# Process-layer top-k selection: equality test and mask sum moved from Pool to the Vector engine, with the first pair's ScalarE evacuation rescheduled

A Trainium2 kernel in raw Bass, reviewed for correctness before it was run.

## The reference

~~~python
import numpy as np
import jax
import jax.numpy as jnp
def _softmax(x, axis=-1):
    return jax.nn.softmax(x, axis=axis)
def _gelu(x):
    return jax.nn.gelu(x, approximate=True)
def _silu(x):
    return jax.nn.silu(x)
def _sigmoid(x):
    return jax.nn.sigmoid(x)
def _layernorm(x, axis=-1, eps=1e-05):
    m = jnp.mean(x, axis=axis, keepdims=True)
    v = jnp.var(x, axis=axis, keepdims=True)
    return (x - m) / jnp.sqrt(v + eps)
def _scatter_add(tgt, idx, src, axis=0):
    return tgt.at[idx].add(src)
def _segment_sum(src, seg, n):
    return jax.ops.segment_sum(src, seg, n)
kernel_name = 'mk_vit_tower_d1_tok_img512_r4_ce720e'
def setup_inputs(seed: int=0):
    np.random.seed(seed)
    _w = jnp.asarray
    def _rec_inputs():
        import jax
        import jax.numpy as jnp
        _rk = jax.random.key(seed)
        x = -0.000222058 + 0.999998 * jax.random.normal(jax.random.fold_in(_rk, 1), (32, 3, 64, 64), jnp.float32)
        return x
    x = _rec_inputs()
    def _L0_tok_setup():
        import jax, jax.numpy as jnp
        import numpy as np
        IMG, P, C, D = (64, 16, 3, 128)
        NP = (IMG // P) ** 2
        PD = P * P * C
        key = jax.random.key(seed)
        k1, k2, k3 = jax.random.split(key, 3)
        x = jax.random.normal(k1, (128, C, IMG, IMG), dtype=jnp.float32)
        W = jax.random.normal(k2, (D, PD), dtype=jnp.float32) * (1.0 / np.sqrt(PD))
        b = jax.random.normal(k3, (D,), dtype=jnp.float32) * 0.01
        return {'x': x, 'W': W, 'b': b}
    _L0_tok_all = _L0_tok_setup()
    _L0_tok_in = {k: v for k, v in _L0_tok_all.items() if k in ('W', 'b')}
    del _L0_tok_all
    def _L0_attn_setup():
        import jax, jax.numpy as jnp
        import numpy as np
        D_MODEL = 128
        N = 64
        L_MAX = 512
        BATCH = 8
        DT = 0.1
        def _compute_kernel(L_param, P_left, P_right, B, C, log_dt):
            I = jnp.eye(N, dtype=L_param.dtype)
            L_mat = I * jnp.exp(L_param)[:, None, :]
            P = jnp.einsum('dnk,dkm->dnm', P_left, P_right)
            A = -L_mat + P
            dt = jnp.exp(log_dt)
            A = A * dt[..., None]
            Bd = B * dt
            M = I - A / 2
            dA = jnp.linalg.solve(M, I + A / 2)
            dB = jnp.linalg.solve(M, Bd[..., None])[..., 0]
            def step(state, _):
                k_t = jnp.einsum('dn,dn->d', C, state)
                new_state = jnp.einsum('dnm,dm->dn', dA, state)
                return (new_state, k_t)
            _, k = jax.lax.scan(step, dB, None, length=L_MAX)
            return k.T
        key = jax.random.key(seed)
        ks = jax.random.split(key, 6)
        x = jax.random.normal(ks[0], (BATCH, L_MAX, D_MODEL), dtype=jnp.float32)
        L_param = jnp.full((D_MODEL, N), 0.5, dtype=jnp.float32)
        P_left = 0.01 * jax.random.normal(ks[1], (D_MODEL, N, 2), dtype=jnp.float32)
        P_right = 0.01 * jax.random.normal(ks[2], (D_MODEL, 2, N), dtype=jnp.float32)
        B = jax.random.normal(ks[3], (D_MODEL, N), dtype=jnp.float32) / np.sqrt(N).astype(np.float32)
        C = jax.random.normal(ks[4], (D_MODEL, N), dtype=jnp.float32) / np.sqrt(N).astype(np.float32)
        D = jnp.ones((D_MODEL,), dtype=jnp.float32)
        log_dt = jnp.log(DT * jnp.ones((D_MODEL, 1), dtype=jnp.float32))
        return {'x': x, 'L_param': L_param, 'P_left': P_left, 'P_right': P_right, 'B': B, 'C': C, 'D': D, 'log_dt': log_dt}
    _L0_attn_all = _L0_attn_setup()
    _L0_attn_in = {k: v for k, v in _L0_attn_all.items() if k in ('L_param', 'P_left', 'P_right', 'B', 'C', 'D', 'log_dt')}
    del _L0_attn_all
    def _L0_ffn_setup():
        import jax, jax.numpy as jnp
        import numpy as np
        K_INPUT, K_PROCESS, K_OUTPUT = (64, 128, 64)
        def _gelu(x):
            return jax.nn.gelu(x, approximate=False)
        key = jax.random.key(seed)
        ks = jax.random.split(key, 6)
        d_model, n_in, n_proc, n_out, d_pv = (128, 512, 256, 512, 64)
        B, S = (2, 256)
        def xavier(k, shape):
            std = (2.0 / (shape[0] + shape[1])) ** 0.5
            return jax.random.normal(k, shape, dtype=jnp.float32) * std
        return {'x': jax.random.normal(ks[0], (B, S, d_model), dtype=jnp.float32), 'input_patterns': xavier(ks[1], (n_in, d_model)), 'process_input_weights': xavier(ks[2], (n_proc, n_in)), 'process_values': xavier(ks[3], (n_proc, d_pv)), 'output_input_weights': xavier(ks[4], (n_out, d_pv)), 'output_patterns': xavier(ks[5], (n_out, d_model))}
    _L0_ffn_all = _L0_ffn_setup()
    _L0_ffn_in = {k: v for k, v in _L0_ffn_all.items() if k in ('input_patterns', 'process_input_weights', 'process_values', 'output_input_weights', 'output_patterns')}
    del _L0_ffn_all
    return {'x': x, 'L0_tok_W': _L0_tok_in['W'], 'L0_tok_b': _L0_tok_in['b'], 'L0_attn_L_param': _L0_attn_in['L_param'], 'L0_attn_P_left': _L0_attn_in['P_left'], 'L0_attn_P_right': _L0_attn_in['P_right'], 'L0_attn_B': _L0_attn_in['B'], 'L0_attn_C': _L0_attn_in['C'], 'L0_attn_D': _L0_attn_in['D'], 'L0_attn_log_dt': _L0_attn_in['log_dt'], 'L0_ffn_input_patterns': _L0_ffn_in['input_patterns'], 'L0_ffn_process_input_weights': _L0_ffn_in['process_input_weights'], 'L0_ffn_process_values': _L0_ffn_in['process_values'], 'L0_ffn_output_input_weights': _L0_ffn_in['output_input_weights'], 'L0_ffn_output_patterns': _L0_ffn_in['output_patterns']}
def reference(x, L0_tok_W, L0_tok_b, L0_attn_L_param, L0_attn_P_left, L0_attn_P_right, L0_attn_B, L0_attn_C, L0_attn_D, L0_attn_log_dt, L0_ffn_input_patterns, L0_ffn_process_input_weights, L0_ffn_process_values, L0_ffn_output_input_weights, L0_ffn_output_patterns):
    import jax
    import jax.numpy as jnp
    def _L0_tok_ref(x, W, b):
        import jax, jax.numpy as jnp
        import numpy as np
        IMG, P, C, D = (64, 16, 3, 128)
        NP = (IMG // P) ** 2
        PD = P * P * C
        B, c, H, Wd = x.shape
        xp = x.reshape(B, c, H // P, P, Wd // P, P)
        xp = xp.transpose(0, 2, 4, 1, 3, 5).reshape(B, NP, c * P * P)
        return jnp.einsum('bnk,dk->bnd', xp, W) + b
    def _L0_attn_ref(x, L_param, P_left, P_right, B, C, D, log_dt):
        import jax, jax.numpy as jnp
        import numpy as np
        D_MODEL = 128
        N = 64
        L_MAX = 512
        BATCH = 8
        DT = 0.1
        def _compute_kernel(L_param, P_left, P_right, B, C, log_dt):
            I = jnp.eye(N, dtype=L_param.dtype)
            L_mat = I * jnp.exp(L_param)[:, None, :]
            P = jnp.einsum('dnk,dkm->dnm', P_left, P_right)
            A = -L_mat + P
            dt = jnp.exp(log_dt)
            A = A * dt[..., None]
            Bd = B * dt
            M = I - A / 2
            dA = jnp.linalg.solve(M, I + A / 2)
            dB = jnp.linalg.solve(M, Bd[..., None])[..., 0]
            def step(state, _):
                k_t = jnp.einsum('dn,dn->d', C, state)
                new_state = jnp.einsum('dnm,dm->dn', dA, state)
                return (new_state, k_t)
            _, k = jax.lax.scan(step, dB, None, length=L_MAX)
            return k.T
        batch, L, _ = x.shape
        xt = jnp.transpose(x, (0, 2, 1))
        kernel = _compute_kernel(L_param, P_left, P_right, B, C, log_dt)
        n_fft = 2 * L_MAX
        kf = jnp.fft.rfft(kernel, n=n_fft)
        xf = jnp.fft.rfft(xt, n=n_fft)
        y = jnp.fft.irfft(xf * kf, n=n_fft)[..., :L]
        y = y + D[None, :, None] * xt
        return jnp.transpose(y, (0, 2, 1))
    def _L0_ffn_ref(x, input_patterns, process_input_weights, process_values, output_input_weights, output_patterns):
        import jax, jax.numpy as jnp
        import numpy as np
        K_INPUT, K_PROCESS, K_OUTPUT = (64, 128, 64)
        def _gelu(x):
            return jax.nn.gelu(x, approximate=False)
        B, S, d_model = x.shape
        n_in = input_patterns.shape[0]
        input_acts = _gelu(jnp.einsum('bsd,nd->bsn', x, input_patterns))
        top_in_acts, top_in_idx = jax.lax.top_k(input_acts, K_INPUT)
        bi = jnp.arange(B)[:, None, None]
        si = jnp.arange(S)[None, :, None]
        input_repr = jnp.zeros((B, S, n_in), dtype=x.dtype).at[bi, si, top_in_idx].set(top_in_acts)
        process_acts = _gelu(jnp.einsum('bsn,pn->bsp', input_repr, process_input_weights))
        top_p_acts, top_p_idx = jax.lax.top_k(process_acts, K_PROCESS)
        sel_values = process_values[top_p_idx]
        p_weights = jax.nn.softmax(top_p_acts, axis=-1)
        agg_value = jnp.einsum('bsk,bskd->bsd', p_weights, sel_values)
        output_acts = _gelu(jnp.einsum('bsd,od->bso', agg_value, output_input_weights))
        top_o_acts, top_o_idx = jax.lax.top_k(output_acts, K_OUTPUT)
        sel_patterns = output_patterns[top_o_idx]
        out = jnp.einsum('bsk,bskm->bsm', top_o_acts, sel_patterns)
        return out
    h = _L0_tok_ref(x, L0_tok_W, L0_tok_b)
    h = h + _L0_attn_ref(_layernorm(h, axis=-1), L0_attn_L_param, L0_attn_P_left, L0_attn_P_right, L0_attn_B, L0_attn_C, L0_attn_D, L0_attn_log_dt)
    h = h + _L0_ffn_ref(_layernorm(h, axis=-1), L0_ffn_input_patterns, L0_ffn_process_input_weights, L0_ffn_process_values, L0_ffn_output_input_weights, L0_ffn_output_patterns)
    return h
_drawn_inputs = setup_inputs
def setup_inputs(seed=0):
    import zlib
    import numpy as np
    out = dict(_drawn_inputs(seed))
    spreads = {'L0_attn_L_param': (0.5, 0.6),
     'L0_attn_D': (1.0, 0.2),
     'L0_attn_log_dt': (-2.3025851249694824, 0.6)}
    factors = {'L0_tok_b': 5.655,
     'L0_attn_P_left': 8.0,
     'L0_attn_P_right': 8.0,
     'L0_attn_B': 5.643,
     'L0_attn_C': 6.662,
     'L0_ffn_input_patterns': 8.0,
     'L0_ffn_process_input_weights': 8.0,
     'L0_ffn_process_values': 8.0,
     'L0_ffn_output_input_weights': 8.0,
     'L0_ffn_output_patterns': 8.0}
    for name, (base, spread) in spreads.items():
        noise = np.random.default_rng([zlib.crc32(name.encode()), seed]).standard_normal(out[name].shape)
        drawn = base * np.exp(spread * noise) if base else spread * noise
        out[name] = jnp.asarray(drawn.astype(out[name].dtype))
    for name, factor in factors.items():
        out[name] = (out[name] * factor).astype(out[name].dtype)
    return out
~~~

## The kernel before

This version passed the check below.

Parts that the change does not touch are left out, as marked.

~~~python
import concourse.bass as bass
from concourse import mybir
from contextlib import ExitStack
FP32 = mybir.dt.float32
ALU = mybir.AluOpType
ACT = mybir.ActivationFunctionType
AX = mybir.AxisListType
P = 128
BATCH = 32
PATCHES = 16
TOK = BATCH * PATCHES
TILES = TOK // P
IMGS = P // PATCHES
KC = 6
XG = 3
STATE = 64
TAPS = PATCHES
HALF = TAPS // 2
N_IN, N_PROC, N_OUT, D_PV = 512, 256, 512, 64
K_IN, K_PROC, K_OUT = 64, 128, 64
EPS = 1e-5
GAUSS_MEAN = 0.3989
DENSITY_OUT = 0.2059
AIM_OUT, AIM_PROC = 53, 118
START_OUT = (2.95, 3.1)
STEP_OUT, STEP_PROC = 0.9, 0.85
TINY = 1e-30
PARTS_OUT, PARTS_PROC = 8, 4
RANKS = 24
LOW = -3.0e38
PICKED = -1.0e38
C_L, C_PL, C_PR, C_B, C_C = 0, STATE, 3 * STATE, 5 * STATE, 6 * STATE
C_D, C_DT = 7 * STATE, 7 * STATE + 1
C_TB = C_DT + 1
SSM_COLS = 7 * STATE + 3
NORM1_AT = (2, 4)
DVE_DIAG = 12
WARM_NORM = 4
WARM_LAYER = (22, 8, 12, 8, 8, 10, 12)
FIRST_TAPS = 4
WARM = 10
# ... lines 42 to 65 left out
def build(nc, x_t, w_t, ssm, ip_t, piw_t, pv, oiw_t, op, out):
    ctx = ExitStack()
    with ctx:
        def sb(name, shape, dtype=FP32):
            return ctx.enter_context(nc.sbuf_tensor(name, shape, dtype))
        def pb(name, shape):
            return ctx.enter_context(nc.psum_tensor(name, shape, FP32))
        def sem(name):
            return ctx.enter_context(nc.semaphore(name))
# ... lines 75 to 162 left out
        rank = sb("rank", [P, 3 * TILES])
        thr = sb("thr", [P, 3 * TILES])
        after = sb("after", [P, 3 * TILES])
        pick_a = sb("pick_a", [P, TILES, RANKS])
        pick_b = sb("pick_b", [P, TILES, RANKS])
        above2 = sb("above2", [P, TILES, N_PROC])
        equal2 = sb("equal2", [P, TILES, N_PROC])
        order2 = sb("order2", [P, TILES, N_PROC])
        tied2 = sb("tied2", [P, TILES, N_PROC])
        mask2 = sb("mask2", [P, TILES, N_PROC])
        n_above2 = sb("n_above2", [P, TILES])
        proofs = sb("proofs", [P, 8, TILES])
# ... lines 175 to 201 left out
        s_tap = sem("s_tap")
        s_late_tap = sem("s_late_tap")
        s_diag = sem("s_diag")
        s_late_diag = sem("s_late_diag")
        s_opened = sem("s_opened")
        s_warm, s_warmed = sem("s_warm"), sem("s_warmed")
        s_h = sem("s_h")
        s_ht = sem("s_ht")
        s_htok = sem("s_htok")
        s_hsq, s_std1 = sem("s_hsq"), sem("s_std1")
        s_ipc_z, s_ipc = sem("s_ipc_z"), sem("s_ipc")
        s_var, s_rstd = sem("s_var"), sem("s_rstd")
        s_xn, s_xnp, s_xnt = sem("s_xn"), sem("s_xnp"), sem("s_xnt")
        s_conv = sem("s_conv")
        s_h2 = sem("s_h2")
        s_h2tok = sem("s_h2tok")
        s_z1, s_g1 = sem("s_z1"), sem("s_g1")
        s_guess = [[sem(f"s_guess{s}{n}") for n in range(3)] for s in range(3)]
        s_started = sem("s_started")
        s_rank = sem("s_rank")
        s_below = sem("s_below")
        s_thr = sem("s_thr")
        s_equal = sem("s_equal")
        s_tied = sem("s_tied")
        s_mask = sem("s_mask")
        s_dve_count = [sem(f"s_dve_count{n}") for n in range(3)]
        s_count = [[sem(f"s_count{s}{n}") for n in range(3)] for s in range(3)]
        s_bad = sem("s_bad")
        s_nbad = sem("s_nbad")
        s_redo = sem("s_redo")
        fast, general = Layer(sem, "fast"), Layer(sem, "general")
        STEP = (STEP_OUT, STEP_PROC, STEP_OUT)
        WIDTH = (N_IN, N_PROC, N_OUT)
        PAIRS = ((0, 1), (2, 3))
        def on_dve(s, t):
            return s == 0 and t == 1
        def guess_at(s, n, t):
            j = s * TILES + t
            return guess[:, n, j:j + 1] if n < 2 else ranked[:, j, 0:1]
        def count_there(eng, s, n, t):
            if on_dve(s, t):
                eng.wait_ge(s_dve_count[n], 1)
            else:
                eng.wait_ge(s_count[s][n], t + 1 - (s == 0 and t > 1))
        vr = par[:, C_PR:C_PR + 2 * STATE].rearrange("p (i n) -> p i n", i=2)
        pl = par[:, C_PL:C_PL + 2 * STATE].rearrange("p (i n) -> p i n", i=2)
# ... lines 248 to 269 left out
        def _(pool):
            G = nc.gpsimd
# ... lines 272 to 276 left out
            G.iota(iota[:, :], pattern=[[1, RANKS]], base=0, channel_multiplier=0,
                   allow_small_or_imprecise_dtypes=True).then_inc(s_const, 1)
            pool.wait_ge(s_zeroed, 1)
            G.affine_select(out=ident[:, :], in_=ident[:, :], compare_op=ALU.not_equal, fill=1.0,
                            base=0, pattern=[[-1, P]], channel_multiplier=1).then_inc(s_const, 1)
            pool.wait_ge(s_const, 5)
            G.tensor_scalar(centre[:, :], ident[:, :], -1.0 / P, None, ALU.add).then_inc(s_const, 1)
            def norm1_std(n):
                rows = slice(2 * n, 2 * n + 2)
                pool.wait_ge(s_hsq, 2 * n + 2)
                G.tensor_scalar(var1[:, rows], hsq[:, rows], 1.0 / P, EPS, ALU.mult, ALU.add).then_inc(s_pool, 1)
                pool.wait_ge(s_pool, n + 1)
                G.tensor_tensor(rstd1[:, rows], var1[:, rows], minus_half[:, 0:2], ALU.pow).then_inc(s_std1, 1)
            pool.wait_ge(s_ig, 2)
            for i in range(2):
                G.tensor_tensor(yv[:, i, :], vr[:, i, :], ig[:, :], ALU.mult).then_inc(s_y, 1)
            G.tensor_tensor(a_diag[:, :], g_minus[:, :], ig[:, :], ALU.mult).then_inc(s_y, 1)
            pool.wait_ge(s_y, 3)
            G.tensor_tensor(decayed_y[:, :], a_diag[:, :], par[:, C_C:C_C + STATE], ALU.mult).then_inc(s_decayed_y, 1)
            for k in range(HALF):
                pool.wait_ge(s_state, k + 1)
                if k < HALF - 1:
                    G.tensor_tensor(decayed_x[:, :], a_diag[:, :], states[:, k, :], ALU.mult).then_inc(s_decayed_x, 1)
                if k:
                    pool.wait_ge(s_adjoint, k)
                    G.tensor_tensor(decayed_y[:, :], a_diag[:, :], adjoint[:, (k - 1) % 2, :],
                                    ALU.mult).then_inc(s_decayed_y, 1)
# ... lines 304 to 306 left out
            for n in range(2):
                pool.wait_ge(s_var, n + 1)
                G.tensor_tensor(rstd[:, 2 * n:2 * n + 2], vare[:, 2 * n:2 * n + 2], minus_half[:, 0:2],
                                ALU.pow).then_inc(s_rstd, 1)
            def prepare(s, t):
                j = s * TILES + t
                width, density, aim = WIDTH[s], (0.3989 if s == 1 else DENSITY_OUT), (AIM_PROC if s == 1 else AIM_OUT)
                rate = STEP[s] / (2.0 * width * GAUSS_MEAN * width * density)
                if on_dve(s, t):
                    tiles, factor, shift = slice(j, j + 1), 2 * rate, -2 * aim * rate
                elif on_dve(s, t + 1):
                    tiles, factor, shift = slice(j, j + 1), -rate, (width - 2 * aim) * rate
                else:
                    tiles, factor, shift = slice(j, j + 2), -rate, (width - 2 * aim) * rate
                G.tensor_scalar(slope[:, tiles], gsum[:, tiles], factor, 0.0, ALU.mult, ALU.add).then_inc(s_pool, 1)
                G.tensor_scalar(base[:, tiles], gsum[:, tiles], shift, 0.0, ALU.mult, ALU.add).then_inc(s_pool, 1)
            def first_guess(s, a_done, pair):
                for t in pair:
                    pool.wait_ge(a_done, t + 1)
                    if s != 1:
                        j = s * TILES + t
                        G.tensor_scalar(guess[:, 0, j:j + 1], gsum[:, j:j + 1], START_OUT[s // 2] / WIDTH[s], 0.0,
                                        ALU.mult, ALU.add).then_inc(s_guess[s][0], 1)
                prepare(s, pair[0])
                if on_dve(s, pair[1]):
                    prepare(s, pair[1])
                pool.wait_ge(s_pool, 4 + 2 * (2 * s + pair[0] // 2 + 1))
            def correct(s, n, pair):
                rows = slice(s * TILES + pair[0], s * TILES + pair[1] + 1)
                if s != 1 or n:
                    pool.wait_ge(s_guess[s][n], (pair[1] + 1) * (2 if s == 1 else 1))
                old = tiny[:, 0:1].broadcast_to([P, 2]) if s == 1 and n == 0 else guess[:, n, rows]
                G.tensor_tensor(start[:, n, rows], base[:, rows], old, ALU.add).then_inc(s_started, 1)
                pool.wait_ge(s_started, 2 * (2 * s + pair[0] // 2) + n + 1)
                for t in pair:
                    j = s * TILES + t
                    count_there(pool, s, n, t)
                    G.tensor_scalar(guess_at(s, n + 1, t), counted[:, j, n:n + 1], slope[:, j:j + 1],
                                    start[:, n, j:j + 1], ALU.mult, ALU.add).then_inc(s_guess[s][n + 1], 1)
                    if s == 1:
                        pool.wait_ge(s_guess[s][n + 1], 2 * t + 1)
                        G.tensor_scalar(guess_at(s, n + 1, t), guess_at(s, n + 1, t), TINY, None,
                                        ALU.max).then_inc(s_guess[s][n + 1], 1)
            def rank_of_kth(s, pair):
                k = K_PROC if s == 1 else K_OUT
                for t in pair:
                    count_there(pool, s, 2, t)
                for t in pair:
                    j = s * TILES + t
                    if on_dve(s, t):
                        tiles, factor, shift = slice(j, j + 1), -1.0, float(k)
                    elif on_dve(s, t + 1):
                        tiles, factor, shift = slice(j, j + 1), 0.5, k - WIDTH[s] / 2.0
                    elif t == pair[0]:
                        tiles, factor, shift = slice(j, j + 2), 0.5, k - WIDTH[s] / 2.0
                    else:
                        continue
                    last = G.tensor_scalar(rank[:, tiles], counted[:, tiles, 2], factor, shift, ALU.mult, ALU.add)
                last.then_inc(s_rank, 1)
            def equal_to_threshold(pair):
                for t in pair:
                    pool.wait_ge(s_thr, t + 1)
                    G.tensor_scalar(equal2[:, t, :], g2[:, t, :], thr[:, TILES + t:TILES + t + 1], None,
                                    ALU.is_equal).then_inc(s_equal, 1)
            def mask_of_picked(t):
                pool.wait_ge(s_tied, t // 2 + 1)
                G.tensor_tensor(mask2[:, t, :], tied2[:, t, :], above2[:, t, :], ALU.add).then_inc(s_mask, 1)
            first, second = PAIRS
            for pair in PAIRS:
                first_guess(0, s_g1, pair)
                for n in range(2):
                    correct(0, n, pair)
                rank_of_kth(0, pair)
            for t in second:
                G.tensor_tensor(below[:, t, :], sign_out[:, t % 2, :], g1[:, t, :], ALU.mult).then_inc(s_below, 1)
            first_guess(1, fast.a_proc, first)
            for n in range(2):
                correct(1, n, first)
            rank_of_kth(1, first)
            equal_to_threshold(first)
            first_guess(1, fast.a_proc, second)
            correct(1, 0, second)
            mask_of_picked(first[1])
            correct(1, 1, second)
            rank_of_kth(1, second)
            equal_to_threshold(second)
            mask_of_picked(second[1])
            for pair in PAIRS:
                first_guess(2, fast.a_out, pair)
                for n in range(2):
                    correct(2, n, pair)
                rank_of_kth(2, pair)
        @block.scalar
        def _(act):
            A = nc.scalar
            act.dma_start(wt[:, :, :], w_t).then_inc(s_w, 16)
            act.wait_ge(s_par, 16)
            A.activation(el[:, :], par[:, C_L:C_L + STATE], ACT.Exp).then_inc(s_exp, 1)
            A.activation(dt[:, :], par[:, C_DT:C_DT + 1], ACT.Exp).then_inc(s_exp, 1)
            act.wait_ge(s_const, 6)
            A.activation(gelu_junk[:, :], tiny[:, :], ACT.Gelu).then_inc(s_gelu_table, 1)
            def diagonal(k, value):
                A.activation(tap_diag[:, k, :], ident[:, :], ACT.Copy, scale=value).then_inc(s_diag, 1)
            def tap(k):
                act.wait_ge(s_cs, k + 1)
                A.activation(csum[:, :], cs[:, k, :], ACT.Identity, accum_out=taps[:, k:k + 1]).then_inc(s_tap, 1)
                value = taps[:, k:k + 1]
                if k == 0:
# ... lines 415 to 419 left out
                diagonal(k, value)
            for n, pair in enumerate(PAIRS):
                act.wait_ge(s_h, n + 1)
                A.activation(h_t[:, n * 2 * P:(n + 1) * 2 * P], ps_a[n][:, 0:2 * P], ACT.Identity,
                             bias=par[:, C_TB:C_TB + 1]).then_inc(s_ht, 1)
                act.wait_ge(s_htok, n + 1)
                for t in pair:
                    A.activation(norm_junk[:, t, :], ps_t[n][:, t % 2, :], ACT.Square,
                                 accum_out=hsq[:, t:t + 1]).then_inc(s_hsq, 1)
            for n, pair in enumerate(PAIRS):
                if n == 0:
                    tap(0)
# ... lines 432 to 447 left out
            def count(s, n, t, src):
                j = s * TILES + t
                if s == 1 and n == 0:
                    at = tiny[:, 0:1]
                else:
                    act.wait_ge(s_guess[s][n], 2 * (t + 1) if s == 1 else t + 1)
                    at = guess_at(s, n, t)
                if n == 0 and t >= 2 and not on_dve(s, t - 2):
# ... lines 456 to 460 left out
                A.activation(sign_out[:, t % 2, 0:WIDTH[s]], src[:, t, :], ACT.Sign, scale=-1.0, bias=at,
                             accum_out=counted[:, j, n:n + 1]).then_inc(s_count[s][n], 1)
            def move_in(run, t):
                act.wait_ge(run.picked_in_t, t + 1)
                A.activation(rt[:, t % 2, :], ps_t[t % 2][:, :, :], ACT.Copy).then_inc(run.in_t, 1)
            def gelu_proc(run, t):
                act.wait_ge(run.z_proc, t + 1)
                j = TILES + t
                A.activation(g2[:, t, :], ps_q[t % 2][:, 0:N_PROC], ACT.Gelu,
                             accum_out=gsum[:, j:j + 1]).then_inc(run.a_proc, 1)
            def exp_proc(run, t):
                act.wait_ge(run.top_proc, t + 1)
                A.mul(neg_max[:, t:t + 1], top8[:, t, 0:1], -1.0).then_inc(run.neg_max, 1)
                act.wait_ge(run.neg_max, t + 1)
                A.activation(e2[:, t, :], g2[:, t, :], ACT.Exp, bias=neg_max[:, t:t + 1]).then_inc(run.exp_proc, 1)
            def move_weights(run, t):
                act.wait_ge(run.weights_t, t + 1)
# ... lines 478 to 486 left out
                             accum_out=gsum[:, j:j + 1]).then_inc(run.a_out, 1)
            def move_out(run, t):
                act.wait_ge(run.picked_out_t, t + 1)
                A.activation(rt3[:, :, t * P:(t + 1) * P], ps_t[t % 2][:, :, :], ACT.Copy).then_inc(run.out_t, 1)
            def gelu_in(t):
                act.wait_ge(s_z1, t + 1)
                act.wait_ge(s_rstd, t // 2 + 1)
                A.activation(g1[:, t, :], ps_z[t % 2][:, :], ACT.Gelu, scale=rstd[:, t:t + 1],
                             accum_out=gsum[:, t:t + 1]).then_inc(s_g1, 1)
            gelu_in(0)
            gelu_in(1)
            act.wait_ge(s_g1, 1)
            count(0, 0, 0, g1)
            gelu_in(2)
            count(0, 1, 0, g1)
            gelu_in(3)
            count(0, 2, 0, g1)
            act.wait_ge(s_g1, TILES)
            for n in range(3):
                for t in PAIRS[1]:
                    count(0, n, t, g1)
                if n == 1:
                    for t in PAIRS[0]:
                        move_in(fast, t)
            first, second = PAIRS
            def counts(s, n, pair, src, src_ready):
                for t in pair:
                    if n == 0:
                        act.wait_ge(src_ready, t + 1)
                    count(s, n, t, src)
            def aggregate(run, pair):
                for t in pair:
                    move_weights(run, t)
                for t in pair:
                    move_agg(run, t)
                for t in pair:
                    gelu_out(run, t)
            for t in first:
                gelu_proc(fast, t)
            counts(1, 0, first, g2, fast.a_proc)
            for t in first:
                count(1, 1, t, g2)
                move_in(fast, t + 2)
            counts(1, 2, first, g2, fast.a_proc)
            for t in second:
                gelu_proc(fast, t)
            counts(1, 0, second, g2, fast.a_proc)
            for t in first:
                exp_proc(fast, t)
            counts(1, 1, second, g2, fast.a_proc)
            for t in second:
                exp_proc(fast, t)
            for t in first:
                move_weights(fast, t)
            act.wait_ge(s_gelu_table, 1)
            A.activation(gelu_junk[:, :], tiny[:, :], ACT.Gelu).then_inc(s_gelu_table, 1)
            counts(1, 2, second, g2, fast.a_proc)
            for t in first:
                move_agg(fast, t)
            for t in first:
                gelu_out(fast, t)
            for n in range(2):
                counts(2, n, first, g3, fast.a_out)
            for t in second:
                move_weights(fast, t)
            counts(2, 2, first, g3, fast.a_out)
            for t in second:
                move_agg(fast, t)
            for t in second:
                gelu_out(fast, t)
            counts(2, 0, second, g3, fast.a_out)
            counts(2, 1, second, g3, fast.a_out)
            for t in first:
                move_out(fast, t)
            counts(2, 2, second, g3, fast.a_out)
            for t in second:
                move_out(fast, t)
            act.wait_ge(s_redo, 1)
            with act.If(act.value_load(redo[0:1, 0:1]) != 0):
                for pair in PAIRS:
                    for t in pair:
                        move_in(general, t)
                    for t in pair:
                        gelu_proc(general, t)
                for t in range(TILES):
                    exp_proc(general, t)
                for pair in PAIRS:
                    aggregate(general, pair)
                for t in range(TILES):
                    move_out(general, t)
        @block.vector
        def _(dve):
            V = nc.vector
# ... lines 580 to 590 left out
            dve.wait_ge(s_exp, 2)
            n = step(V.tensor_scalar(hdt[:, :], dt[:, :], 0.5, None, ALU.mult))
            after_step(n)
            n = step(V.tensor_scalar(g[:, :], el[:, :], hdt[:, 0:1], None, ALU.mult))
            after_step(n)
            n = step(V.tensor_scalar(g_plus[:, :], g[:, :], 1.0, None, ALU.add))
            V.tensor_scalar(g_minus[:, :], g[:, :], -1.0, 1.0, ALU.mult, ALU.add).then_inc(s_ig, 1)
            after_step(n)
            V.reciprocal(ig[:, :], g_plus[:, :]).then_inc(s_ig, 1)
# ... lines 600 to 643 left out
            V.scalar_tensor_tensor(out=states[:, 0, :], in0=xf[:, 1, :], scalar=half_bdot[:, 1:2],
                                   in1=half_x[:, :], op0=ALU.mult, op1=ALU.add).then_inc(s_state, 1)
            dve.wait_ge(s_y, 3)
            for k in range(HALF):
# ... lines 648 to 654 left out
                if more_x:
                    after_step(done_x)
                    dve.wait_ge(s_decayed_x, k + 1)
                    half_x_at = step(V.scalar_tensor_tensor(out=half_x[:, :], in0=xf[:, 0, :], scalar=wdot[:, 0:1],
                                                            in1=decayed_x[:, :], op0=ALU.mult, op1=ALU.add))
                after_step(done_y)
                dve.wait_ge(s_decayed_y, k + 1)
                half_y_at = step(V.scalar_tensor_tensor(out=half_y[:, :], in0=yv[:, 0, :], scalar=udot[:, 0:1],
                                                        in1=decayed_y[:, :], op0=ALU.mult, op1=ALU.add))
                if more_x:
                    after_step(half_x_at)
                    V.scalar_tensor_tensor(out=states[:, k + 1, :], in0=xf[:, 1, :], scalar=wdot[:, 1:2],
                                           in1=half_x[:, :], op0=ALU.mult, op1=ALU.add).then_inc(s_state, 1)
                after_step(half_y_at)
                V.scalar_tensor_tensor(out=adjoint[:, k % 2, :], in0=yv[:, 1, :], scalar=udot[:, 1:2],
                                       in1=half_y[:, :], op0=ALU.mult, op1=ALU.add).then_inc(s_adjoint, 1)
            dve.wait_ge(s_adjoint, HALF)
            for k in range(HALF, TAPS):
                dot(taps[:, k:k + 1], adjoint[:, (HALF - 1) % 2, :], states[:, k - HALF, :], k - HALF).then_inc(s_late_tap, 1)
            dve.wait_ge(s_const, 6)
            for k in range(DVE_DIAG, TAPS):
                dve.wait_ge(s_late_tap, k - HALF + 1)
                V.tensor_scalar(tap_diag[:, k, :], ident[:, :], taps[:, k:k + 1], None, ALU.mult).then_inc(s_late_diag, 1)
            dve.wait_ge(s_conv, 1)
            for n in range(2):
                V.tensor_tensor(h2_t[:, n * 2 * P:(n + 1) * 2 * P], ps_c[:, n * 2 * P:(n + 1) * 2 * P],
                                h_t[:, n * 2 * P:(n + 1) * 2 * P], ALU.add).then_inc(s_h2, 1)
            for n, pair in enumerate(PAIRS):
                dve.wait_ge(s_h2tok, n + 1)
                for t in pair:
# ... lines 685 to 688 left out
                after_step(k)
                V.tensor_scalar(vare[:, 2 * n:2 * n + 2], mv[:, 2 * n:2 * n + 2, 1], EPS, None,
                                ALU.add).then_inc(s_var, 1)
            def count_above(s, n, t, src):
                j = s * TILES + t
                dve.wait_ge(s_guess[s][n], t + 1)
                V.tensor_scalar(above_out[:, :], src[:, t, :], guess_at(s, n, t), None, ALU.is_gt, ALU.add,
                                accum_out=counted[:, j, n:n + 1]).then_inc(s_dve_count[n], 1)
            def candidates(s, pair, src, parts):
# ... lines 698 to 701 left out
                for t in pair:
                    if s == 0 and pair == PAIRS[1]:
                        dve.wait_ge(s_below, t - 1)
                        done[t] = 0
                    else:
                        dve.wait_ge(s_guess[s][2], 2 * (t + 1) if s == 1 else t + 1)
                        done[t] = step(V.scalar_tensor_tensor(out=below[:, t, 0:width], in0=src[:, t, :],
                                                              scalar=guess_at(s, 2, t), in1=src[:, t, :],
                                                              op0=ALU.is_le, op1=ALU.mult))
                for t in pair:
                    if done[t]:
# ... lines 713 to 717 left out
                for r in range(RANKS // 8):
                    for t in pair:
                        j = s * TILES + t
                        after_step(done[t])
                        done[t] = step(V.max(out=ranked[:, j, 1 + 8 * r:9 + 8 * r], in_=held[t][:, t, 0:8 * parts]))
                    if r < RANKS // 8 - 1:
                        for t in pair:
                            j = s * TILES + t
                            after_step(done[t])
                            source, held[t] = held[t], cand_left[r]
                            done[t] = step(V.match_replace(out=held[t][:, t, 0:8 * parts],
                                                           in_to_replace=ranked[:, j, 1 + 8 * r:9 + 8 * r],
                                                           in_values=source[:, t, 0:8 * parts], imm_value=LOW))
            def threshold(s, pair):
                dve.wait_ge(s_rank, 2 * s + pair[0] // 2 + 1)
                after_step(steps[0])
                for t in pair:
                    j = s * TILES + t
                    pick = V.scalar_tensor_tensor(out=pick_a[:, t, :], in0=iota[:, :], scalar=rank[:, j:j + 1],
                                                  in1=ranked[:, j, 0:RANKS], op0=ALU.is_equal, op1=ALU.mult,
                                                  accum_out=thr[:, j:j + 1])
                    if s == 1:
                        pick.then_inc(s_thr, 1)
                    else:
                        m = step(pick)
                if s != 1:
                    for t in pair:
                        j = s * TILES + t
                        step(V.scalar_tensor_tensor(out=pick_b[:, t, :], in0=iota[:, :], scalar=rank[:, j:j + 1],
                                                    in1=ranked[:, j, 1:RANKS + 1], op0=ALU.is_equal,
                                                    op1=ALU.mult, accum_out=after[:, j:j + 1]))
                    after_step(m)
            def prove_patterns(s):
                rows = slice(s * TILES, (s + 1) * TILES)
                at = 3 * (s // 2)
                after_step(steps[0])
                n = step(V.tensor_reduce(out=last8[:, rows], in_=cands[s][:, :, 7:8 * PARTS_OUT:8],
                                         axis=AX.X, op=ALU.max))
                step(V.tensor_tensor(proofs[:, at, :], ranked[:, rows, 1], ranked[:, rows, 0], ALU.is_lt))
                step(V.tensor_tensor(proofs[:, at + 1, :], after[:, rows], thr[:, rows], ALU.is_lt))
                after_step(n)
                step(V.tensor_tensor(proofs[:, at + 2, :], last8[:, rows], thr[:, rows], ALU.is_lt))
            def prove_process():
                step(V.tensor_scalar(proofs[:, 6, :], n_above2[:, :], float(K_PROC), None, ALU.is_le))
                step(V.tensor_scalar(proofs[:, 7, :], order2[:, :, N_PROC - 1], float(K_PROC), None, ALU.is_ge))
            def keep_largest(s, pair, src, done):
                candidates(s, pair, src, PARTS_OUT)
                threshold(s, pair)
                for t in pair:
                    j = s * TILES + t
                    V.scalar_tensor_tensor(out=r1[:, t, :], in0=src[:, t, :], scalar=thr[:, j:j + 1],
                                           in1=src[:, t, :], op0=ALU.is_ge, op1=ALU.mult).then_inc(done, 1)
            def finish_weights(run, t, mask, scalar, op0):
                dve.wait_ge(run.exp_proc, t + 1)
                V.scalar_tensor_tensor(out=p2[:, t, :], in0=mask, scalar=scalar, in1=e2[:, t, :],
                                       op0=op0, op1=ALU.mult, accum_out=sum_p[:, t:t + 1]).then_inc(run.weights, 1)
                dve.wait_ge(run.weights, t + 1)
                V.reciprocal(inv_sum[:, t:t + 1], sum_p[:, t:t + 1]).then_inc(run.inv_sum, 1)
            for n in range(3):
                count_above(0, n, 1, g1)
            for pair in PAIRS:
                keep_largest(0, pair, g1, fast.picked_in)
            def row_maxima(pair):
                for t in pair:
                    dve.wait_ge(fast.a_proc, t + 1)
                    V.max(out=top8[:, t, :], in_=g2[:, t, :]).then_inc(fast.top_proc, 1)
            row_maxima(PAIRS[0])
            for pair in PAIRS:
                candidates(1, pair, g2, PARTS_PROC)
                threshold(1, pair)
                for t in pair:
                    j = TILES + t
                    dve.wait_ge(s_thr, t + 1)
                    m = step(V.tensor_scalar(above2[:, t, :], g2[:, t, :], thr[:, j:j + 1], None, ALU.is_gt,
                                             ALU.add, accum_out=n_above2[:, t:t + 1]))
                if pair == PAIRS[0]:
                    row_maxima(PAIRS[1])
                for t in pair:
                    after_step(m - (pair[1] - t))
                    dve.wait_ge(s_equal, t + 1)
                    n = step(V.tensor_tensor_scan(order2[:, t, :], equal2[:, t, :], equal2[:, t, :],
                                                  n_above2[:, t:t + 1], ALU.add, ALU.max))
                for t in reversed(pair):
                    after_step(n - (pair[1] - t))
                    tie = V.scalar_tensor_tensor(out=tied2[:, t, :], in0=order2[:, t, :], scalar=float(K_PROC),
                                                 in1=equal2[:, t, :], op0=ALU.is_le, op1=ALU.mult)
                    if t == pair[1]:
                        tie.then_inc(s_tied, 1)
                    else:
                        m = step(tie)
                after_step(m)
                m = step(V.tensor_tensor(mask2[:, pair[0], :], tied2[:, pair[0], :], above2[:, pair[0], :], ALU.add))
                after_step(m)
                finish_weights(fast, pair[0], mask2[:, pair[0], :], 1.0, ALU.mult)
                dve.wait_ge(s_mask, pair[0] // 2 + 1)
                finish_weights(fast, pair[1], mask2[:, pair[1], :], 1.0, ALU.mult)
            prove_patterns(0)
            prove_process()
            for pair in PAIRS:
                keep_largest(2, pair, g3, fast.picked_out)
            def results(run, pair):
                for t in pair:
                    tokens = slice(t * P, (t + 1) * P)
                    dve.wait_ge(run.y, t + 1)
                    V.tensor_tensor(o_sb[:, tokens], ps_y[t % 2][:, 0:P], h2_t[:, tokens], ALU.add).then_inc(run.result, 1)
            results(fast, PAIRS[0])
            prove_patterns(2)
            after_step(steps[0])
            n = step(V.tensor_reduce(out=good[:, :], in_=proofs[:, :, :], axis=AX.XY, op=ALU.min))
            after_step(n)
            V.tensor_scalar(bad[:, :], good[:, :], -1.0, 1.0, ALU.mult, ALU.add).then_inc(s_bad, 1)
            results(fast, PAIRS[1])
            dve.wait_ge(s_nbad, 1)
            V.tensor_copy(redo[:, :], ps_q[1][0:1, 0:1]).then_inc(s_redo, 1)
            dve.wait_ge(s_redo, 1)
            with dve.If(dve.value_load(redo[0:1, 0:1]) != 0):
                def mark_largest(src, width, k):
                    for r in range(k // 8):
                        now = src if r == 0 else left[:, 0:width]
                        n = step(V.max(out=v8[:, :], in_=now))
                        after_step(n)
# ... lines 839 to 841 left out
                def keep_marked(src, t, done):
                    V.scalar_tensor_tensor(out=r1[:, t, :], in0=left[:, :], scalar=PICKED, in1=src[:, t, :],
                                           op0=ALU.is_le, op1=ALU.mult).then_inc(done, 1)
                    dve.wait_ge(done, t + 1)
                for t in range(TILES):
                    mark_largest(g1[:, t, :], N_IN, K_IN)
                    keep_marked(g1, t, general.picked_in)
                for t in range(TILES):
                    dve.wait_ge(general.a_proc, t + 1)
                    V.max(out=top8[:, t, :], in_=g2[:, t, :]).then_inc(general.top_proc, 1)
                for t in range(TILES):
                    mark_largest(g2[:, t, :], N_PROC, K_PROC)
                    finish_weights(general, t, left[:, 0:N_PROC], PICKED, ALU.is_le)
                for t in range(TILES):
                    dve.wait_ge(general.a_out, t + 1)
# ... lines 857 to 861 left out
        def _(pe):
            T = nc.tensor
# ... lines 864 to 880 left out
            def tokens_in_front(n):
                pe.wait_ge(s_ht, n + 1)
                for t in PAIRS[n]:
                    last = T.matmul(ps_t[n][:, t % 2, :], h_t[:, t * P:(t + 1) * P], centre[:, :], start=True,
                                    stop=True)
# ... lines 886 to 897 left out
            def channels_in_front(n):
# ... lines 899 to 901 left out
                last.then_inc(s_xnp, 1)
            def convolve(first, images, taps_now):
                tokens = slice(first * PATCHES, (first + images) * PATCHES)
                src = xn_t[:, tokens].rearrange("p (b n) -> p b n", b=images)
# ... lines 906 to 1017 left out
def kernel(**inputs):
# ... lines 1019 to 1037 left out
    aps = [nc.dram_tensor(k, v.shape, mybir.dt.from_np(v.dtype), kind="ExternalInput").ap()
           for k, v in arrays.items()]
    out = nc.dram_tensor("out", (P, TOK), FP32, kind="ExternalOutput").ap()
# ... lines 1041 to 1044 left out
~~~

## The change

The change gathers the second top-k selection, threshold, equality, strict comparison, tie scan and mask, on the Vector engine. The Pool handshakes `s_thr`, `s_equal`, `s_tied` and `s_mask` are removed, and the existing `step`/`after_step` counter orders the chain instead. Both tiles of a pair go through each stage side by side, so that one tile's latency covers the other's. On ScalarE the first pair's `move_in` now follows all the first-layer counts, so that those counts are not held up by the transposes.

~~~diff
--- before.py
+++ after.py
@@ -219,12 +219,8 @@
         s_guess = [[sem(f"s_guess{s}{n}") for n in range(3)] for s in range(3)]
         s_started = sem("s_started")
         s_rank = sem("s_rank")
         s_below = sem("s_below")
-        s_thr = sem("s_thr")
-        s_equal = sem("s_equal")
-        s_tied = sem("s_tied")
-        s_mask = sem("s_mask")
         s_dve_count = [sem(f"s_dve_count{n}") for n in range(3)]
         s_count = [[sem(f"s_count{s}{n}") for n in range(3)] for s in range(3)]
         s_bad = sem("s_bad")
         s_nbad = sem("s_nbad")
@@ -362,16 +358,8 @@
                     else:
                         continue
                     last = G.tensor_scalar(rank[:, tiles], counted[:, tiles, 2], factor, shift, ALU.mult, ALU.add)
                 last.then_inc(s_rank, 1)
-            def equal_to_threshold(pair):
-                for t in pair:
-                    pool.wait_ge(s_thr, t + 1)
-                    G.tensor_scalar(equal2[:, t, :], g2[:, t, :], thr[:, TILES + t:TILES + t + 1], None,
-                                    ALU.is_equal).then_inc(s_equal, 1)
-            def mask_of_picked(t):
-                pool.wait_ge(s_tied, t // 2 + 1)
-                G.tensor_tensor(mask2[:, t, :], tied2[:, t, :], above2[:, t, :], ALU.add).then_inc(s_mask, 1)
             first, second = PAIRS
             for pair in PAIRS:
                 first_guess(0, s_g1, pair)
                 for n in range(2):
@@ -382,16 +370,12 @@
             first_guess(1, fast.a_proc, first)
             for n in range(2):
                 correct(1, n, first)
             rank_of_kth(1, first)
-            equal_to_threshold(first)
             first_guess(1, fast.a_proc, second)
             correct(1, 0, second)
-            mask_of_picked(first[1])
             correct(1, 1, second)
             rank_of_kth(1, second)
-            equal_to_threshold(second)
-            mask_of_picked(second[1])
             for pair in PAIRS:
                 first_guess(2, fast.a_out, pair)
                 for n in range(2):
                     correct(2, n, pair)
@@ -504,11 +488,8 @@
             act.wait_ge(s_g1, TILES)
             for n in range(3):
                 for t in PAIRS[1]:
                     count(0, n, t, g1)
-                if n == 1:
-                    for t in PAIRS[0]:
-                        move_in(fast, t)
             first, second = PAIRS
             def counts(s, n, pair, src, src_ready):
                 for t in pair:
                     if n == 0:
@@ -520,8 +501,10 @@
                 for t in pair:
                     move_agg(run, t)
                 for t in pair:
                     gelu_out(run, t)
+            for t in first:
+                move_in(fast, t)
             for t in first:
                 gelu_proc(fast, t)
             counts(1, 0, first, g2, fast.a_proc)
             for t in first:
@@ -735,12 +718,9 @@
                     j = s * TILES + t
                     pick = V.scalar_tensor_tensor(out=pick_a[:, t, :], in0=iota[:, :], scalar=rank[:, j:j + 1],
                                                   in1=ranked[:, j, 0:RANKS], op0=ALU.is_equal, op1=ALU.mult,
                                                   accum_out=thr[:, j:j + 1])
-                    if s == 1:
-                        pick.then_inc(s_thr, 1)
-                    else:
-                        m = step(pick)
+                    m = step(pick)
                 if s != 1:
                     for t in pair:
                         j = s * TILES + t
                         step(V.scalar_tensor_tensor(out=pick_b[:, t, :], in0=iota[:, :], scalar=rank[:, j:j + 1],
@@ -786,32 +766,27 @@
                 candidates(1, pair, g2, PARTS_PROC)
                 threshold(1, pair)
                 for t in pair:
                     j = TILES + t
-                    dve.wait_ge(s_thr, t + 1)
+                    n = step(V.tensor_scalar(equal2[:, t, :], g2[:, t, :], thr[:, j:j + 1], None, ALU.is_equal))
                     m = step(V.tensor_scalar(above2[:, t, :], g2[:, t, :], thr[:, j:j + 1], None, ALU.is_gt,
                                              ALU.add, accum_out=n_above2[:, t:t + 1]))
                 if pair == PAIRS[0]:
                     row_maxima(PAIRS[1])
                 for t in pair:
-                    after_step(m - (pair[1] - t))
-                    dve.wait_ge(s_equal, t + 1)
+                    after_step(m - 2 * (pair[1] - t))
                     n = step(V.tensor_tensor_scan(order2[:, t, :], equal2[:, t, :], equal2[:, t, :],
                                                   n_above2[:, t:t + 1], ALU.add, ALU.max))
-                for t in reversed(pair):
+                for t in pair:
                     after_step(n - (pair[1] - t))
-                    tie = V.scalar_tensor_tensor(out=tied2[:, t, :], in0=order2[:, t, :], scalar=float(K_PROC),
-                                                 in1=equal2[:, t, :], op0=ALU.is_le, op1=ALU.mult)
-                    if t == pair[1]:
-                        tie.then_inc(s_tied, 1)
-                    else:
-                        m = step(tie)
-                after_step(m)
-                m = step(V.tensor_tensor(mask2[:, pair[0], :], tied2[:, pair[0], :], above2[:, pair[0], :], ALU.add))
-                after_step(m)
-                finish_weights(fast, pair[0], mask2[:, pair[0], :], 1.0, ALU.mult)
-                dve.wait_ge(s_mask, pair[0] // 2 + 1)
-                finish_weights(fast, pair[1], mask2[:, pair[1], :], 1.0, ALU.mult)
+                    m = step(V.scalar_tensor_tensor(out=tied2[:, t, :], in0=order2[:, t, :], scalar=float(K_PROC),
+                                                    in1=equal2[:, t, :], op0=ALU.is_le, op1=ALU.mult))
+                for t in pair:
+                    after_step(m - (pair[1] - t))
+                    n = step(V.tensor_tensor(mask2[:, t, :], tied2[:, t, :], above2[:, t, :], ALU.add))
+                for t in pair:
+                    after_step(n - (pair[1] - t))
+                    finish_weights(fast, t, mask2[:, t, :], 1.0, ALU.mult)
             prove_patterns(0)
             prove_process()
             for pair in PAIRS:
                 keep_largest(2, pair, g3, fast.picked_out)
~~~

## The check

The check is the build for the chip, then a run in the instruction-level simulator with its race detector on. The run must end, and the outputs must be finite and agree with the reference within bounds. The ways it can end:

A. it passes
B. a data race: two accesses to the same memory (SBUF, PSUM or DRAM) that nothing orders, a PSUM bank conflict among them
C. a semaphore race: a wait that different increments can meet, or an increment or clear that is not ordered with a wait and can change what the wait sees
D. deadlock or hang: instructions wait on each other for ever, whether the build finds the cycle, the simulator stops, or the run times out
E. NaN or inf turns up in an output or on the way
F. wrong values: finite, but they differ from the reference by more than the check allows
G. a read of memory that was never written or still holds another tile's data, or an access out of bounds
H. the build refuses the kernel: no space, an operand or instruction that the hardware rules do not allow, or a check of the builder such as low-precision accumulation
I. the chip stops the program with an error

## The review, before the run

**Threshold into comparisons (`thr`, DVE to DVE).** This place deserves the least trust. `threshold(1, pair)` writes `thr[:, j:j + 1]` through `accum_out` of `pick`, now counted by `m = step(pick)`. The only wait on that count, `after_step(m)`, is indented under `if s != 1:`. That line is not in the diff, so with `s == 1` the function returns with no wait after the picks.

The old caller closed this gap with `dve.wait_ge(s_thr, t + 1)`, which the change deletes. What follows immediately is `n = step(V.tensor_scalar(equal2[:, t, :], g2[:, t, :], thr[:, j:j + 1], ...))`, then `above2` with the same scalar.

Take the first pair, with S the step count on entry to `threshold`.
- `after_step(steps[0])` waits for S.
- The picks become S+1 (t=0) and S+2 (t=1).
- `equal2`/`above2` for t=0 become S+3 and S+4. For t=1 they become S+5 and S+6.
- The next step wait is `after_step(m - 2 * (pair[1] - t))`, which is S+4 before the t=0 scan.

All four readers of `thr` therefore issue with only S awaited. `step` only attaches an increment; it does not wait.

Program order on the Vector engine does not close this. The Trainium skill's VectorE page says the drain does not make a same-engine read-after-write safe, and its stale case is a `[P,1]` statistic used as the next operation's scalar. It also says one intervening operation removed the staleness on silicon, and here at least one lies between each pick and its reader. That is no semaphore edge, however.

This kernel places a wait on such dependences even with work between. `g_plus` reaches `reciprocal` across `g_minus` with `after_step(n)`, and the s != 1 path waits on `m` across two `pick_b` instructions. A race detector that follows semaphores should report the write and read of `thr`. The second pair repeats it.

**Rest of the new DVE chain.** With base a = S+2:
- equal/above are a+1 to a+4. The scans wait for a+2 and a+4, which cover `equal2` and `n_above2` of their own tile. `row_maxima` uses `top_proc`, so it does not shift the count.
- Scans are a+5 and a+6. The `tied2` instructions wait for those.
- `tied2` is a+7 and a+8. The mask sums wait for those, and `above2` was already awaited.
- Masks are a+9 and a+10. `finish_weights` waits for the right one. Safe.

**Buffer reuse.** `equal2`, `above2`, `tied2`, `order2` and `mask2` are indexed by tile, so nothing in flight is overwritten. `pick_a` is rewritten for s=2 only after `after_step(steps[0])`, which now counts the s=1 picks.

**Pool.** The removed calls incremented none of the remaining semaphores. The `s_pool`, `s_started`, `s_guess` and `s_rank` targets are unchanged. No shown code still names the four removed semaphores.

**ScalarE.** `move_in(fast, t)` for the first pair still precedes its `gelu_proc` and the interleaved `move_in(fast, t + 2)`, so the `in_t` order is kept. Counts at n=2 for the second pair need only Pool guesses, which come from earlier counts, so no new cycle appears. Those counts write `sign_out` and `counted`, and nothing there relied on the earlier `move_in`.

**Reads of g2.** `candidates` waits on `s_guess`, and `row_maxima` waits on `fast.a_proc`, before these comparisons.

**Shapes and numerics.** The equality is the same operation on the same fp32 data with a `[P,1]` scalar. The mask is still tied plus above. If the simulator executes in order, the values would be right, so the ordering report comes first.

Chances: A 9%, B 84%, C 1%, D 2%, E 1%, F 2%, G 0.5%, H 0.5%, I 0%.

Forecast: B

## The result

The version failed with a data race.

~~~text
RaceCondition: Single-core race (core 0)
READ(thr) without proper synchronization with prior op WRITE(thr) which is DVE instruction #203, but this READ is only synchronized with DVE instructions through #202.
Prior Instruction I-969 : DVE TensorScalarPtr wait:S[s_dve]>=159 out=[dt.float32@pick_a_set:[[96, 128], [1, 24]], dt.float32@thr_set+4:[[12, 128], [1, 1]]] in=[dt.float32@iota_set:[[24, 128], [1, 24]], dt.float32@rank_set+4:[[12, 128], [1, 1]], dt.float32@ranked_set+100:[[300, 128], [1, 24]]] op0=AluOpType.is_equal reverse0=False op1=AluOpType.mult reverse1=False apply_transpose=False is_tensor_scalar_addr=False is_scalar_tensor_tensor=True is_tensor_tensor_scan=False negate_second_output=False  update:S[s_dve]++1
Current Instruction I-971 : DVE TensorScalarPtr out=[dt.float32@equal2_set:[[1024, 128], [1, 256]]] in=[dt.float32@g2_set:[[1024, 128], [1, 256]], dt.float32@thr_set+4:[[12, 128], [1, 1]]] op0=AluOpType.is_equal reverse0=False op1=AluOpType.bypass reverse1=False apply_transpose=False is_tensor_scalar_addr=False is_scalar_tensor_tensor=False is_tensor_tensor_scan=False negate_second_output=False  update:S[s_dve]++1
~~~

## The repair

A later version passed the same check. Against the failing version:

~~~diff
--- before.py
+++ after.py
@@ -720,19 +720,19 @@
                                                   in1=ranked[:, j, 0:RANKS], op0=ALU.is_equal, op1=ALU.mult,
                                                   accum_out=thr[:, j:j + 1])
                     m = step(pick)
                 if s != 1:
                     for t in pair:
                         j = s * TILES + t
                         step(V.scalar_tensor_tensor(out=pick_b[:, t, :], in0=iota[:, :], scalar=rank[:, j:j + 1],
                                                     in1=ranked[:, j, 1:RANKS + 1], op0=ALU.is_equal,
                                                     op1=ALU.mult, accum_out=after[:, j:j + 1]))
-                    after_step(m)
+                after_step(m)
             def prove_patterns(s):
                 rows = slice(s * TILES, (s + 1) * TILES)
                 at = 3 * (s // 2)
                 after_step(steps[0])
                 n = step(V.tensor_reduce(out=last8[:, rows], in_=cands[s][:, :, 7:8 * PARTS_OUT:8],
                                          axis=AX.X, op=ALU.max))
                 step(V.tensor_tensor(proofs[:, at, :], ranked[:, rows, 1], ranked[:, rows, 0], ALU.is_lt))
                 step(V.tensor_tensor(proofs[:, at + 1, :], after[:, rows], thr[:, rows], ALU.is_lt))
                 after_step(n)
~~~

## Why

The reported pair is the first pick and the first equality test of the process layer. `thr` is `[P, 3 * TILES]` with `TILES` 4, so the offset in `thr_set+4` is column 4. That is `j = s * TILES + t` with s = 1 and t = 0. The other offsets agree: `pick_a_set` and `equal2_set` start at 0, and `ranked_set+100` is row 4 at 25 columns per row (300 over 12 rows). The writer I-969 is therefore `pick` for t = 0 in `threshold(1, PAIRS[0])`. The reader I-971 is `n = step(V.tensor_scalar(equal2[:, t, :], g2[:, t, :], thr[:, j:j + 1], None, ALU.is_equal))` for t = 0. In code order only the pick for t = 1 stands between them.

The write goes through `accum_out=thr[:, j:j + 1]`. The change counts it with `m = step(pick)`, which the printed instruction shows as `update:S[s_dve]++1`. An increment orders nothing until something waits for it. The wait on that value, `after_step(m)`, was indented under `if s != 1:`, so the s = 1 call returned without it. The caller used to wait with `dve.wait_ge(s_thr, t + 1)`, and the change deleted that line together with the semaphore.

The numbers match. I-969 carries `wait:S[s_dve]>=159`, which comes from `after_step(steps[0])` in `threshold`. If `steps[0]` was 159 there, the two picks are steps 160 and 161, `equal2` and `above2` of t = 0 are 162 and 163, and those of t = 1 are 164 and 165. I-971 has no wait at all. It inherits only the wait for 159, which lies before the pick. The tool puts this in its own instruction numbering as a writer `#203` and a reader ordered only `through #202`.

The repair moves one line. `after_step(m)` leaves the `if s != 1:` block and now runs for every s. For s = 1, `m` belongs to the second pick, step 161 in the first pair. The wait stands in front of `equal2` of t = 0, and the Vector engine's queue is in order, so it covers all four readers of the pair. The second pair goes through the same function.

This is a cure. It adds a real edge from the writes to the reads; it does not hide them from the detector. For s = 0 and s = 2 the wait stays in the same place, after the two `pick_b` instructions.

The rest of the original change stays in the passing version: the removed Pool helpers and semaphores, the move of `move_in`, and the scan, tie and mask chain with its `after_step(m - 2 * (pair[1] - t))`. With the wait after the picks in place, they pass the check.

The failing run reports one pair. It does not show that `above2`, the t = 1 readers or the second pair would have been reported too, although the code leaves them equally unordered. It also does not show whether the output values would have been right. The bodies of `step` and `after_step` are among the omitted lines; their behaviour is read from the printed `wait` and `update` fields and from their use.

## On a chip

Harm on a chip is possible but not shown: the Trainium skill's "VectorE: DVE Perf Modes" page says the drain after a Vector instruction does not make a same-engine read-after-write safe, and it measured a `[P,1]` statistic read stale when used as the very next instruction's scalar operand. The same page says one intervening Vector instruction removed the staleness, and the other pick stands between the reported pair, so silicon may give the right value there. That measurement used `tensor_reduce` and a ScalarE accumulator output, not this instruction, so it gives no guarantee.

## The review in hindsight

The review was right, and the step that decided it was reading an unchanged line against the changed ones. It noted that `after_step(m)` "is indented under `if s != 1:`" and that the deleted `dve.wait_ge(s_thr, t + 1)` had closed the gap that this leaves.

It then counted S, S+1, S+2 and on, and found that the first step wait after the picks is S+4, in front of the scan. With S = 159 this is the situation in the tool's message, down to the tile and the `equal2` reader. It also separated program order, and the page's remark on an intervening operation, from a semaphore edge, which is the distinction the detector applied.

Its clearance of the remaining chain and of the ScalarE move is borne out by the later version, which keeps them and passes. No real flaw shows in the part that the runs test.

## What to carry to other kernels

When a change moves a consumer onto the producer's engine and drops the cross-engine semaphore, find the wait that now replaces the deleted one, on every branch of the shared helper. Switching the producer to another counter adds only an increment; there is no edge until a wait that covers that value, or an explicit drain, stands before the first reader. On the Vector engine a `[P,1]` accumulator result used as a later scalar operand needs such a wait or an explicit drain even though both instructions sit in one in-order queue.
